# A change to a kernel

A Trainium2 kernel in raw Bass for eight cores. Each change is traced through the code before it is run; then its result is given, and at the end why.

## The inputs

From the reference program:

~~~python
kernel_name = 'mk_conv_preact_d2_conv_nhwc192_0cebe4'
~~~

The reference program's inputs, by name, type and shape, before any split over the cores:

~~~text
x: float32 [64, 56, 56, 192]
L0_conv_qkv_w: float32 [192, 576]
L0_conv_qkv_b: float32 [576]
L0_conv_proj_w: float32 [192, 192]
L0_conv_proj_b: float32 [192]
L0_conv_rel_table: float32 [169, 6]
L1_conv_w: float32 [3, 3, 1, 192]
L1_conv_b: float32 [192]
~~~

## The kernel

This version passes the check below. Parts that the changes do not touch are left out, as marked.

~~~python
import concourse.bass as bass
from concourse import mybir
from contextlib import ExitStack
CORES = 8
BATCH, HH, WW, CH = 64, 56, 56, 192
IMAGES = BATCH // CORES
WS, SHIFT, HEADS = 7, 3, 6
HD = CH // HEADS
STRIPS = HH // WS
WIN = WW // WS
L = WS * WS
TOK = WIN * L
PIX = HH * WW
ALL = IMAGES * STRIPS
MAIN = 128
TAIL = CH - MAIN
WP = 64
WN = 50
NX = 3
GROUP = CH // 32
EPS = 1e-5
LAG_STATS, LAG_NORM, LAG_SCORES, LAG_OUT, LAG_PROJ, LAG_CONV, LAG_TAIL = -10, -1, 1, 2, 3, 11, 12
XW = 60
MAIN_ROWS = 59
HALF = 28
TAIL_ROWS = 31
TAPS = (4, 0, 1, 2, 3, 5, 6, 7, 8)
MAIN_DRAIN, TAIL_DRAIN = 3, 2
CONSTS = 8
MAIN_STEP, TAIL_STEP = 2 * WS, 8
STEPS = STRIPS // 2
SHARES = 4
RING = 4
SCALE = float(HD) ** -0.5
def swin_conv_kernel(nc, x, wqkv, vecs, bias, mask, gavg, convw, ident_d, y_main, y_tail):
    f32, f32r = mybir.dt.float32, mybir.dt.float32r
    ALU, ACT, AX = mybir.AluOpType, mybir.ActivationFunctionType, mybir.AxisListType
    ctx = ExitStack()
    with ctx:
        def sb(name, shape, dt=f32):
            return ctx.enter_context(nc.sbuf_tensor(name, shape, dt))
        def sem(name):
            return ctx.enter_context(nc.semaphore(name))
        XS = PIX
        Xm = sb("Xm", [128, NX * XS])
        Xt = sb("Xt", [128, NX * XS // 2])
        x1m = sb("x1m", [128, 2 * MAIN_ROWS * XW])
        x1t = sb("x1t", [128, 2 * TAIL_ROWS * XW])
        XN = WIN * WP
        nm = sb("nm", [128, TOK])
        nt = sb("nt", [TAIL, TOK])
        xmh = sb("xmh", [128, 2, XN], f32r)
        xml = sb("xml", [128, 2, XN], f32r)
        xts = sb("xts", [128, 2, XN], f32r)
        qm = sb("qm", [128, 2, TOK])
        km = sb("km", [128, 2, TOK])
        qt = sb("qt", [TAIL, 2, TOK])
        kt = sb("kt", [TAIL, 2, TOK])
        V = sb("V", [128, 2, WIN, 3, 64])
# ... lines 60 to 62 left out
        rc = sb("rc", [128, 2, 2 * HEADS])
        P = sb("P", [128, 2, 4 * HEADS * 64])
        PT = sb("PT", [128, 2, 3 * 2 * L])
        omh = sb("omh", [128, TOK], f32r)
        oml = sb("oml", [128, TOK], f32r)
        ots = sb("ots", [128, TOK], f32r)
        ym = sb("ym", [128, 2, (MAIN_STEP + 1) * WW])
        yt = sb("yt", [128, 2, TAIL_STEP * WW])
        prod = sb("prod", [128, RING, TAIL_STEP * WW])
        b0 = prod[:, 0, 0:HEADS * L].rearrange("p (h j) -> p h j", j=L)
        mk = prod[:, 1, 0:4 * L].rearrange("p (a b j) -> p a b j", a=2, b=2)
        NW = 3 * CH
        NWP = NW + CH + TAIL
        wf = P[:, :, :].rearrange("p a b -> p (a b)")[:, 0:2 * NWP].rearrange("p (t c) -> p t c", t=2)
        wmh = sb("wmh", [128, NW + CH + TAIL], f32r)
        wml = sb("wml", [128, NW + CH + TAIL], f32r)
        wth = sb("wth", [128, NW + CH + TAIL], f32r)
        wtl = sb("wtl", [128, NW + CH + TAIL], f32r)
        vec = sb("vec", [128, 12])
        zeros = sb("zeros", [128, 2 * MAIN_ROWS])
        BM = sb("BM", [128, 2, 2, HEADS * L])
        G = sb("G", [128, 2, 256])
# ... lines 85 to 99 left out
        rs = sb("rs", [128, 2, 2])
# ... lines 101 to 106 left out
        def bank(name, n=1):
            return ctx.enter_context(nc.psum_tensor(name, [128, n, 512], f32))
        psS, psT, psO, psR = bank("psS", 3), bank("psT"), bank("psO", 2), bank("psR", 2)
        ST0 = 400
# ... lines 111 to 117 left out
        w_high = sem("w_high")
        w_low = sem("w_low")
# ... lines 120 to 122 left out
        p_clear = sem("p_clear")
# ... lines 124 to 129 left out
        x_stats = sem("x_stats")
        normed = sem("normed")
        high = sem("high")
        low_m = sem("low_m")
        low_t = sem("low_t")
        qk_done = sem("qk_done")
        v_done = sem("v_done")
# ... lines 137 to 142 left out
        centred = sem("centred")
# ... lines 144 to 150 left out
        o_high = sem("o_high")
        o_low = sem("o_low")
        proj_done = sem("proj_done")
# ... lines 154 to 157 left out
        gn_pow = [sem("gn1_pow"), sem("gn2_pow")]
# ... lines 159 to 165 left out
        GN_DVE = [9, 15]
        FIX = 12
        def upto(per, strip, part, last=ALL - 1):
            if strip < 0:
                return 0
            if strip > last:
                strip, part = last, per
            return strip * per + part
        def tok(v):
            return v.rearrange("p (w t) -> p w t", t=WP)[:, :, 0:L]
        def wt(v):
            return v.rearrange("p (w t) -> p w t", t=L)
        def xmain(n, r):
            return Xm[:, bass.ds((n % NX) * XS + r * TOK, TOK)]
        def xtail(n, r, p0=None, p1=None):
            p = 0 if r < STRIPS // 2 else 64
            p0, p1 = (p, p + 64) if p0 is None else (p0, p1)
            return Xt[p0:p1, bass.ds((n % NX) * (XS // 2) + r % (STRIPS // 2) * TOK, TOK)]
        def grid(buf, p0, p1, base, rows, r0, nr, c0, ncol):
            v = buf[p0:p1, bass.ds(base, rows * XW)]
            return v.rearrange("p (r c) -> p r c", c=XW)[:, r0:r0 + nr, c0:c0 + ncol]
        def x1main(n, r0, nr, c0, ncol):
            return grid(x1m, 0, 128, (n % 2) * (MAIN_ROWS * XW), MAIN_ROWS, r0, nr, c0, ncol)
        def x1tail(n, p0, p1, r0, nr, c0, ncol):
            return grid(x1t, p0, p1, (n % 2) * (TAIL_ROWS * XW), TAIL_ROWS, r0, nr, c0, ncol)
        def stage(t_img, r, lag):
            k = r - lag
            return t_img + k // STRIPS, k % STRIPS
        def live(n, r):
            return 0 <= n < IMAGES
        def streamed(n, r, until):
            return live(n, r) and not (n == IMAGES - 1 and r // 2 >= until)
        def main_rows(q):
            return MAIN_STEP + (q == STEPS - 1)
        def tail_rows(q):
            return min(TAIL_STEP, TAIL_ROWS - 2 - q * TAIL_STEP)
        def product(q, i):
            return prod[:, i % RING, 0:tail_rows(q) * WW]
        def step(n, r):
            return n * STEPS + r // 2
        LAST_STEP = IMAGES * STEPS - 1
        def closes(n, r):
            return r == STRIPS - 1 and live(n, r)
        def place(n, r, k):
            return (5 * gidx(n, r) + k) % 2
        def gidx(n, r):
            return n * STRIPS + r
        def parts(first, end, banks):
            return [(r, min(8, end - r), bank) for r, bank in zip(range(first, end, 8), banks)]
# ... lines 215 to 218 left out
        def drain_y(k):
            base = drain_at + sum(d[2] for d in drain_list[:k]) * WW
            return Xm[:, base:base + drain_list[k][2] * WW]
        def diagonal(is_tail, tap):
            base = diag_at + (9 * is_tail + tap) * 128
            return Xm[:, base:base + 128]
        def schedule(slot):
            for n in range(-2, IMAGES + 2):
                for r in range(STRIPS):
                    slot(n, r)
        vq, vk, vv, vpj, vcv = (vec[:, i:i + 2] for i in (0, 2, 4, 6, 8))
        block = ctx.enter_context(nc.Block())
        @block.sync
        def _(sp):
            half, quarter = PIX // 2, 4 * TOK
            sp.dma_start(Xm[:, 0:quarter], x[0, 0:128, 0:quarter]).then_inc(x_first[0], 16)
            for p0, c0 in ((0, 0), (64, half)):
                sp.dma_start(Xt[p0:p0 + 64, 0:half], x[0, 128:192, c0:c0 + half]).then_inc(x_first[1], 16)
            sp.dma_start(Xm[:, quarter:PIX], x[0, 0:128, quarter:PIX]).then_inc(x_first[2], 16)
            def slot(n, r):
                m = n + 2
                if r == 3 and 1 <= m < IMAGES:
                    if m == 1:
                        sp.wait_ge(consts, 16 * CONSTS)
                    else:
                        sp.wait_ge(x_loaded, 48 * (m - 1))
                    sp.wait_ge(resid, upto(4, gidx(m - NX, STRIPS - 1), 4))
                    load(m)
                cn, cr = stage(n, r, LAG_CONV)
                if cr % 2 and streamed(cn, cr, MAIN_DRAIN):
                    q = cr // 2
                    sp.wait_ge(conv_m, 8 * (step(cn, cr) + 1))
                    sp.dma_start(y_main[cn, :, q * MAIN_STEP * WW:(q * MAIN_STEP + main_rows(q)) * WW],
                                 ym[:, q % 2, 0:main_rows(q) * WW]).then_inc(stored[q % 2], 16)
                cn, cr = stage(n, r, LAG_TAIL)
                if cr % 2 and streamed(cn, cr, TAIL_DRAIN):
                    q = cr // 2
                    sp.wait_ge(conv_p, 8 * (step(cn, cr) + 1))
                    sp.dma_start(y_tail[cn, :, q * TAIL_STEP * WW:(q * TAIL_STEP + tail_rows(q)) * WW],
                                 yt[:, q % 2, 0:tail_rows(q) * WW]).then_inc(stored_t[q % 2], 16)
            def load(m):
                sp.dma_start(Xm[:, bass.ds((m % NX) * XS, PIX)], x[m, 0:128, :]).then_inc(x_loaded, 16)
                half = PIX // 2
                for p0, c0 in ((0, 0), (64, half)):
                    sp.dma_start(Xt[p0:p0 + 64, bass.ds((m % NX) * half, half)],
                                 x[m, 128:192, c0:c0 + half]).then_inc(x_loaded, 16)
            schedule(slot)
            for k, (is_tail, row, rows, _) in enumerate(drain_list):
                sp.wait_ge(drain_out, k + 1)
                dst = (y_tail if is_tail else y_main)[IMAGES - 1, :, row * WW:(row + rows) * WW]
                sp.dma_start(dst, drain_y(k)).then_inc(drain_stored, 16)
            for b in range(2):
                for sems, until in ((stored, MAIN_DRAIN), (stored_t, TAIL_DRAIN)):
                    steps_done = (IMAGES - 1) * STEPS + until
                    sp.wait_ge(sems[b], 16 * len(range(b, steps_done, 2)))
            sp.wait_ge(drain_stored, 16 * len(drain_list))
        @block.tensor
        def _(pe):
            mm = nc.tensor.matmul
            def split5(out, wc, rhs_m, rhs_ml, rhs_t, w_first):
                terms = ((wmh[:, wc], rhs_m), (wml[:, wc], rhs_m), (wmh[:, wc], rhs_ml),
                         (wth[:, wc], rhs_t), (wtl[:, wc], rhs_t))
                for i, (w, v) in enumerate(terms):
                    a, b = (w, v) if w_first else (v, w)
                    last = mm(out, a, b, start=(i == 0), stop=(i == 4))
                return last
            def fold():
                pe.wait_ge(consts, 16 * CONSTS)
                for tl, c0 in ((0, NW), (1, NW + 128)):
                    mm(psT[:, 0, ST0 + tl:ST0 + tl + 1], wf[:, 0, c0:c0 + 128], vv[:, 0:1], start=True, stop=False)
                    last = mm(psT[:, 0, ST0 + tl:ST0 + tl + 1], wf[0:64, 1, c0:c0 + 128], vv[0:64, 1:2], start=False, stop=True)
                last.then_inc(folded, 1)
            pe.wait_ge(groups_loaded, 16)
            pe.wait_ge(psum_clear, 1)
            def score(r, pair, w, hd):
                q, k = (qt, kt) if hd in (3, 4) else (qm, km)
                p, c0, col = 32 * (3 if hd == 5 else hd % 3), (pair * 2 + w) * L, (hd // 3 * 4 + pair) * L
                return mm(psS[64 * w:64 * w + L, hd % 3, col:col + L], q[p:p + 32, r % 2, c0:c0 + L],
                          k[p:p + 32, r % 2, c0:c0 + L], start=True, stop=True)
            def scores(n, r, h):
                g = gidx(n, r)
                if h == 0:
                    pe.wait_ge(biased, upto(4, g - 1, 4))
                else:
                    pe.wait_ge(biased, upto(4, g, 2))
                w0, w1, w2, w3 = [(pair, w) for pair in (2 * h, 2 * h + 1) for w in range(2)]
                for at, hd in ((w0, 2), (w0, 0), (w0, 1), (w1, 2), (w1, 0), (w1, 1), (w2, 2), (w2, 0), (w3, 2),
# ... lines 306 to 316 left out
            def transpose_probs(n, r, pair):
                g = gidx(n, r)
                if pair % 2 == 0:
                    pe.wait_ge(probs, upto(2, g, pair // 2 + 1))
                if pair:
                    pe.wait_ge(pt_out, upto(4, g, pair))
                for q in range(3):
                    c0 = (pair * HEADS + 2 * q) * 64
                    last = nc.tensor.transpose(psT[:, 0, q * 128:q * 128 + 128],
                                               P[:, r % 2, c0:c0 + 128], ident[:, :])
                last.then_inc(pt_done, 1)
            def attend(n, r, pair):
                g = gidx(n, r)
                if pair == 3:
                    pe.wait_ge(pt_out, upto(4, g, pair + 1))
                if pair == 0:
                    pe.wait_ge(resid, upto(4, g - 1, 4))
                for w in range(2):
                    wi = pair * 2 + w
                    for q in range(3):
                        out = psO[64 * (q % 2):64 * (q % 2) + 64, q // 2, wi * L:wi * L + L]
                        p0 = (q * 2 + w) * L
                        last = mm(out, V[:, r % 2, wi, q, :], PT[:, pair % 2, p0:p0 + L],
                                  start=True, stop=True)
                last.then_inc(av_done, 1)
            def qk(n, r, j):
                g = gidx(n, r)
                if j == 0:
                    pe.wait_ge(low_t, upto(1, g, 1))
                if j < 2:
                    pe.wait_ge(v_out, upto(8, g - 1, 4 * j + 4))
                else:
                    pe.wait_ge(qk_out, upto(4, g, 1))
                split5(psR[:, place(n, r, j), 0:WIN * WN], slice(128 * j, 128 * j + 128), even(xmh[:, r % 2, :]),
                       even(xml[:, r % 2, :]), even(xts[:, r % 2, :]), True).then_inc(qk_done, 1)
            def even(buf):
                return buf.rearrange("k (w t) -> k w t", t=WP)[:, :, 0:WN]
            def windows(buf, p):
                return buf[:, p * 2 * WP:(p + 1) * 2 * WP]
            def values(n, r, i):
                g = gidx(n, r)
                pe.wait_ge(qk_out, upto(4, g, 2 * i + 2))
                for pr in range(2):
                    p = 2 * i + pr
                    last = split5(psR[:, place(n, r, 3 + i), pr * CH:pr * CH + CH], slice(2 * CH, 3 * CH),
                                  windows(xmh[:, r % 2, :], p), windows(xml[:, r % 2, :], p),
                                  windows(xts[:, r % 2, :], p), False)
                last.then_inc(v_done, 1)
            def project(n, r, tl):
                g = gidx(n, r)
                if tl == 0:
                    pe.wait_ge(o_high, upto(2, g, 2))
                    pe.wait_ge(o_low, upto(2, g, 2))
                c0 = NW + 128 * tl
                split5(psO[:, tl, 0:TOK], slice(c0, c0 + 128), omh[:, :], oml[:, :], ots[:, :],
                       True).then_inc(proj_done, 1)
            def averages(k, n, i):
                src = t2[:, k, :] if i else mv[:, k, :, 0]
                pe.wait_ge(gn[k], upto(GN_DVE[k], n, (3 + k, 7 + k)[i], IMAGES - 1))
                for tl in range(2):
                    c0 = ST0 + 8 * k + 4 * i + tl
                    o = psS[:, 0, c0:c0 + 1]
                    mm(o, G[:, 0, 128 * tl:128 * tl + 128], src[:, 0:1], start=True, stop=False)
                    last = mm(o, G[:, 1, 128 * tl:128 * tl + 128], src[:, 1:2], start=False, stop=True)
                last.then_inc(gn_pe[k], 1)
            def slot(n, r):
                s, o, b, p = stage(n, r, LAG_SCORES), stage(n, r, LAG_OUT), (n, r), stage(n, r, LAG_PROJ)
                a1, a2 = stage(n, r, LAG_STATS + 1), stage(n, r, LAG_STATS + 2)
                p1 = stage(n, r, LAG_PROJ + 1)
                if (n, r) == (-1, STRIPS - 1):
                    fold()
                if (n, r) == (0, 0):
                    pe.wait_ge(w_low, 2)
                    pe.wait_ge(pool_ready, 1)
                    pe.wait_ge(bias_ready, 2)
                if (n, r) == (0, LAG_SCORES):
                    pe.wait_ge(p_clear, 1)
                if closes(*p1):
                    averages(1, p1[0], 1)
                if closes(*a1):
                    averages(0, a1[0], 0)
                if closes(*a2):
                    pe.wait_ge(gn[0], upto(GN_DVE[0], a2[0], 8, IMAGES - 1))
                if live(*s):
                    scores(*s, 0)
# ... lines 402 to 439 left out
            pe.wait_ge(pt_out, 4 * ALL)
            pe.wait_ge(resid, 4 * ALL)
            for k, (is_tail, row, rows, out) in enumerate(drain_list):
                if k == len(drain_main):
                    pe.wait_ge(diag_tail, 9)
                for i, tap in enumerate(TAPS):
                    if k == 0:
                        pe.wait_ge(diag_main, i + 1)
                    if is_tail:
                        v = x1tail(last_image, 0, 128, row + tap // 3, rows, tap % 3, WW)
# ... lines 450 to 454 left out
        def _(act):
            A = nc.scalar.activation
            act.dma_start(G[:, :, :], gavg).then_inc(groups_loaded, 16)
            for dst, src in ((vec[:, :], vecs), (wf[:, 0, :], wqkv[0:128, :]),
                             (wf[0:64, 1, :], wqkv[128:192, :]), (wf[64:128, 1, :], wqkv[128:192, :]),
                             (b0[:, :, :], bias), (mk[:, :, :, :], mask), (cw[:, :, :], convw),
                             (ident[:, :], ident_d)):
                act.dma_start(dst, src).then_inc(consts, 16)
            act.wait_ge(consts, 16 * CONSTS)
            A(wmh[:, :], wf[:, 0, :], ACT.Copy).then_inc(w_high, 1)
            A(wth[:, :], wf[:, 1, :], ACT.Copy).then_inc(w_high, 1)
            def normalise(n, r, tl):
                g = gidx(n, r)
                if r == 0 and tl == 0:
                    act.wait_ge(gn[0], upto(GN_DVE[0], n, GN_DVE[0], IMAGES - 1))
                    if n:
                        act.wait_ge(x_loaded, 48 * n)
                if tl == 0:
                    act.wait_ge(low_m, upto(1, g - 1, 1))
                    A(wt(nm[:, :]), wt(xmain(n, r)), ACT.Identity, scale=rs[:, 0, 0:1],
                      bias=nb1[:, 0:1]).then_inc(normed, 1)
                    return
                act.wait_ge(low_t, upto(1, g - 1, 1))
                p0 = 0 if r < STRIPS // 2 else 64
                A(wt(nt[:, :]), wt(xtail(n, r)), ACT.Identity, scale=rs[p0:p0 + 64, 0, 1:2],
                  bias=nb1[p0:p0 + 64, 1:2]).then_inc(normed, 1)
            def split(n, r, tl):
                g = gidx(n, r)
                act.wait_ge(normed, upto(2, g, tl + 1))
                if tl == 0:
                    act.wait_ge(v_done, upto(2, g - 2, 2))
                    A(tok(xmh[:, r % 2, :]), wt(nm[:, :]), ACT.Copy).then_inc(high, 1)
                    return
                A(tok(xts[0:64, r % 2, :]), wt(nt[:, :]), ACT.Copy).then_inc(high, 1)
            def win50(v):
                return v.rearrange("p (w t) -> p w t", t=WN)[:, :, 0:L]
            def evacuate_qk(n, r, j):
                g = gidx(n, r)
                act.wait_ge(qk_done, upto(3, g, j + 1))
                if j == 0:
                    act.wait_ge(s_done, upto(2, g - 2, 2))
                if j == 0:
                    A(wt(qm[:, r % 2, :]), win50(psR[:, place(n, r, j), 0:WIN * WN]), ACT.Identity, scale=SCALE,
                      bias=bq[:, 0:1]).then_inc(qk_out, 1)
                elif j == 1:
                    A(wt(km[:, r % 2, :]), win50(psR[:, place(n, r, j), 0:WIN * WN]), ACT.Identity, bias=vk[:, 0:1]).then_inc(qk_out, 1)
                else:
                    A(wt(qt[:, r % 2, :]), win50(psR[0:64, place(n, r, j), 0:WIN * WN]), ACT.Identity, scale=SCALE,
# ... lines 503 to 505 left out
            def evacuate_v(n, r, i):
                g = gidx(n, r)
                act.wait_ge(v_done, upto(2, g, i + 1))
                for w in range(2):
                    for odd in range(2):
                        src = psR[64 * w:64 * w + 64, place(n, r, 3 + i), 0:2 * CH].rearrange(
                            "p (a q e d) -> p a q e d", a=2, q=3, e=2)[:, :, :, odd, :]
                        dst = V[64 * odd:64 * odd + 64, r % 2, 4 * i + w:4 * i + w + 3:2, :,
                                32 * odd:32 * odd + 32]
                        A(dst, src, ACT.Copy).then_inc(v_out, 1)
            def exponentials(n, r, h):
                g = gidx(n, r)
                act.wait_ge(centred, upto(2, g, h + 1))
                dst = P[:, r % 2, h * 2 * HEADS * 64:(h + 1) * 2 * HEADS * 64].rearrange(
                    "p (s j) -> p s j", j=64)[:, :, 0:L]
                A(dst, sT[:, h, :, :].rearrange("p a (s j) -> p (a s) j", j=L),
                  ACT.Exp).then_inc(exped, 1)
            def evacuate_pt(n, r, pair):
                g = gidx(n, r)
                act.wait_ge(pt_done, upto(4, g, pair + 1))
                if pair > 1:
                    act.wait_ge(av_done, upto(4, g, pair - 1))
                src = psT[:, 0, 0:384].rearrange("p (s i) -> p s i", i=64)[:, :, 0:L]
                A(PT[:, pair % 2, :].rearrange("p (s i) -> p s i", i=L), src,
                  ACT.Copy).then_inc(pt_out, 1)
            def evacuate_o(n, r, tl):
                g = gidx(n, r)
                if tl == 0:
                    act.wait_ge(av_done, upto(4, g, 4))
                    act.wait_ge(proj_done, upto(2, g - 1, 2))
                    A(omh[:, :], psO[:, 0, 0:TOK], ACT.Copy).then_inc(o_high, 1)
                    return
                A(ots[0:64, :], psO[0:64, 1, 0:TOK], ACT.Copy).then_inc(o_high, 1)
            def first_tap(n, r):
                q = r // 2
                if q == 0:
                    act.wait_ge(fixed, FIX * (n + 1))
                if step(n, r) >= 2:
                    act.wait_ge(stored[q % 2], 16 * (step(n, r) // 2))
                y = ym[:, q % 2, 0:main_rows(q) * WW].rearrange("p (a b) -> p a b", b=WW)
                A(y, x1main(n, MAIN_STEP * q + TAPS[0] // 3, main_rows(q), TAPS[0] % 3, WW), ACT.Identity,
                  scale=weff[:, 0, TAPS[0]:TAPS[0] + 1], bias=b2[:, 0:1]).then_inc(conv_start, 1)
            def products(n, r, share):
                q, g = r // 2, step(n, r)
                def shifted(tap):
                    return x1tail(n, 0, 128, TAIL_STEP * q + tap // 3, tail_rows(q), tap % 3, WW)
                if share == 0 and q == 0:
                    act.wait_ge(fixed, FIX * (n + 1))
                if share == 0:
                    if g >= 2:
# ... lines 556 to 564 left out
            def slot(n, r):
# ... lines 566 to 601 left out
                    evacuate_o(*o, 1)
                if live(*s):
                    evacuate_pt(*s, 0)
                if live(*m):
                    split(*m, 0)
                if live(*s):
                    exponentials(*s, 1)
                if live(*m):
                    split(*m, 1)
                if live(*b):
                    evacuate_v(*b, 1)
            def main_diagonals():
                act.wait_ge(gn[1], GN_DVE[1] * IMAGES)
                for i, tap in enumerate(TAPS):
                    A(diagonal(False, tap), ident[:, :], ACT.Copy, scale=weff[:, 0, tap:tap + 1]).then_inc(diag_main, 1)
            schedule(slot)
            for k, (is_tail, _, rows, out) in enumerate(drain_list):
                act.wait_ge(drain_conv, k + 1)
                A(drain_y(k), out[:, 0:rows * WW], ACT.Identity,
                  bias=b2[:, int(is_tail):int(is_tail) + 1]).then_inc(drain_out, 1)
        @block.gpsimd
        def _(pool):
            TT = nc.gpsimd.tensor_tensor
            nc.gpsimd.memset(V[:, :, :, :, :], 0.0)
            for buf in (xmh, xml, xts):
                spare = buf[:, :, :].bitcast(f32).rearrange("p b (w t) -> p (b w) t", t=WP)[:, :, L:WP]
                nc.gpsimd.memset(spare, 0.0)
            for b in range(2):
                nc.gpsimd.memset(x1main(b, 54, 1, 0, XW), 0.0)
                nc.gpsimd.memset(x1tail(b, 0, 128, 26, 5, 0, XW), 0.0)
            nc.gpsimd.memset(half[:, :], -0.5).then_inc(pool_ready, 1)
            def tables():
                pool.wait_ge(consts, 16 * CONSTS)
                for row in range(2):
                    for col in range(2):
                        last = TT(BM[:, row, col, :].rearrange("p (h j) -> p h j", j=L), b0[:, :, :],
                                  mk[:, row, col, :].unsqueeze(1).to_broadcast([128, HEADS, L]), ALU.add)
                last.then_inc(bias_table, 1)
                pool.wait_ge(w_low, 2)
                pool.wait_ge(folded, 1)
                for b in range(2):
                    last = nc.gpsimd.memset(P[:, b, :].rearrange("p (s j) -> p s j", j=64)[:, :, L:64], 0.0)
                last.then_inc(p_clear, 1)
            def per_head(v):
                return v.unsqueeze(2).to_broadcast([128, 2 * HEADS, L])
            def centre(n, r, h):
                g = gidx(n, r)
                pool.wait_ge(maxed, upto(2, g, h + 1))
                v = sT[:, h, :, :].rearrange("p a (s j) -> p (a s) j", j=L)
                TT(v, v, per_head(mx[:, h, :]), ALU.subtract).then_inc(centred, 1)
            def normalise(n, r, h):
                g = gidx(n, r)
                pool.wait_ge(recip, upto(2, g, h + 1))
                v = P[:, r % 2, h * 2 * HEADS * 64:(h + 1) * 2 * HEADS * 64].rearrange(
                    "p (s j) -> p s j", j=64)[:, :, 0:L]
                TT(v, v, per_head(rc[:, h, :]), ALU.mult).then_inc(probs, 1)
            def low(n, r):
                g = gidx(n, r)
                pool.wait_ge(high, upto(2, g, 1))
                TT(tok(xml[:, r % 2, :]), wt(nm[:, :]), tok(xmh[:, r % 2, :].bitcast(f32)), ALU.subtract).then_inc(low_m, 1)
            def low_tail(n, r):
                g = gidx(n, r)
                pool.wait_ge(high, upto(2, g, 2))
                pool.wait_ge(low_m, upto(1, g, 1))
                TT(tok(xts[64:128, r % 2, :]), wt(nt[:, :]), tok(xts[0:64, r % 2, :].bitcast(f32)), ALU.subtract).then_inc(low_t, 1)
                pool.wait_ge(low_t, upto(1, g, 1))
            def add_products(n, r, share):
                q, g = r // 2, step(n, r)
                acc = yt[:, q % 2, 0:tail_rows(q) * WW]
                for i in (2 * share, 2 * share + 1):
                    pool.wait_ge(prods, 9 * g + i + 2)
                    if i:
                        pool.wait_ge(conv_p, 8 * g + i)
                    TT(acc, acc, product(q, i), ALU.add).then_inc(conv_p, 1)
            def power(k, n):
                pool.wait_ge(gn[k], upto(GN_DVE[k], n, 8 + k, IMAGES - 1))
                if n == 0 and k == 0:
                    pool.wait_ge(pool_ready, 1)
                if k == 0:
                    pool.wait_ge(normed, upto(2, gidx(n - 1, STRIPS - 1), 2))
                TT(rs[:, k, :], gve[:, k, :], half[:, :], ALU.pow).then_inc(gn_pow[k], 1)
            def slot(n, r):
                s, m, c = stage(n, r, LAG_SCORES), stage(n, r, LAG_NORM), stage(n, r, LAG_TAIL)
# ... lines 685 to 697 left out
                if closes(*a1):
                    power(0, a1[0])
                if live(*m):
                    low(*m)
                    low_tail(*m)
                if live(*s):
                    normalise(*s, 1)
# ... lines 705 to 708 left out
        def _(dve):
            v_ = nc.vector
            v_.memset(zeros[:, :], 0.0)
            v_.memset(psS[:, :, 0:WIN * L], 0.0).then_inc(psum_clear, 1)
            dve.wait_ge(psum_clear, 1)
            def setup():
                dve.wait_ge(pool_ready, 1)
                dve.wait_ge(w_high, 2)
                v_.tensor_tensor(wml[:, :], wf[:, 0, :], wmh[:, :].bitcast(f32), ALU.subtract).then_inc(w_low, 1)
                v_.tensor_tensor(wtl[:, :], wf[:, 1, :], wth[:, :].bitcast(f32), ALU.subtract).then_inc(w_low, 1)
                v_.tensor_scalar(bq[:, :], vq, SCALE, None, ALU.mult).then_inc(bias_ready, 1)
                v_.reduce_sum(wsum[:, :], cw[:, :, :], AX.X)
            def setup_projection():
                dve.wait_ge(folded, 1)
                v_.tensor_tensor(bp[:, :], psT[:, 0, ST0:ST0 + 2], vpj, ALU.add).then_inc(bias_parts, 1)
                dve.wait_ge(bias_parts, 1)
                v_.tensor_tensor(bpc[:, :], bp[:, :], vcv, ALU.add).then_inc(bias_ready, 1)
# ... lines 726 to 740 left out
            def add_bias(n, r, h):
                g = gidx(n, r)
                dve.wait_ge(s_done, upto(2, g, h + 1))
                if g == 0:
                    dve.wait_ge(bias_table, 1)
                row = int(r == STRIPS - 1)
                table = BM[:, row, 0:1, :].to_broadcast([128, 2, HEADS * L]) if h == 0 else BM[:, row, :, :]
                for h0, h1, c0 in ((0, 3, 2 * h * L), (3, 6, (4 + 2 * h) * L)):
                    out, tab = (v[:, :, h0 * L:h1 * L].rearrange("p a (s j) -> p a s j", j=L)
                                for v in (sT[:, h, :, :], table))
                    src = psS[:, 0:h1 - h0, c0:c0 + 2 * L].rearrange("p s (a j) -> p a s j", a=2)
                    v_.tensor_tensor(out, src, tab, ALU.add).then_inc(biased, 1)
            def maxima(n, r, h):
                g = gidx(n, r)
                dve.wait_ge(biased, upto(4, g, 2 * h + 2))
                v_.reduce_max(mx[:, h, :], sT[:, h, :, :].rearrange("p a (s j) -> p (a s) j", j=L),
                              AX.X).then_inc(maxed, 1)
            def sums(n, r, h):
                g = gidx(n, r)
                dve.wait_ge(exped, upto(2, g, h + 1))
                src = P[:, r % 2, h * 2 * HEADS * 64:(h + 1) * 2 * HEADS * 64].rearrange(
                    "p (s j) -> p s j", j=64)[:, :, 0:L]
                v_.reduce_sum(sm[:, h, :], src, AX.X).then_inc(summed, 1)
            def reciprocals(n, r, h):
                g = gidx(n, r)
                dve.wait_ge(summed, upto(2, g, h + 1))
                if h == 0:
                    dve.wait_ge(probs, upto(2, g - 1, 2))
                v_.reciprocal(rc[:, h, :], sm[:, h, :]).then_inc(recip, 1)
            def o_lows(n, r, tl):
                g = gidx(n, r)
                dve.wait_ge(o_high, upto(2, g, tl + 1))
                if tl == 0:
                    v_.tensor_tensor(oml[:, :], psO[:, 0, 0:TOK], omh[:, :].bitcast(f32), ALU.subtract).then_inc(o_low, 1)
                    return
                v_.tensor_tensor(ots[64:128, :], psO[0:64, 1, 0:TOK], ots[0:64, :].bitcast(f32),
                                 ALU.subtract).then_inc(o_low, 1)
            def residual(n, r, tl):
                g = gidx(n, r)
                dve.wait_ge(proj_done, upto(2, g, tl + 1))
                if r == 0 and tl == 0:
                    dve.wait_ge(conv_m, upto(8, step(n - 2, STRIPS - 1), 8, LAST_STEP))
                    dve.wait_ge(prods, upto(9, step(n - 2, STRIPS - 1), 9, LAST_STEP))
                r0 = WS * r
                cut = 53 - r0 if r == STRIPS - 1 else WS
                def win(v, a0, a1):
                    return v.rearrange("p (w a b) -> p w a b", a=WS, b=WS)[:, :, a0:a1, :]
                def rows(v):
                    return v.rearrange("p a (w b) -> p w a b", b=WS)
                def part(tile_, a0, a1):
                    if tile_ == 0:
                        dst = x1main(n, 1 + r0 + a0 + (a0 >= cut), a1 - a0, 4, WW)
                        src, xin = psO[:, 0, 0:TOK], xmain(n, r)
                    else:
                        up = r < STRIPS // 2
                        row = 1 + r0 + a0 + (a0 >= cut) - (0 if up else HALF)
                        dst = x1tail(n, 0 if up else 64, 64 if up else 128, row, a1 - a0, 4, WW)
                        src, xin = psO[0:64, 1, 0:TOK], xtail(n, r)
                    return v_.tensor_tensor(rows(dst), win(src, a0, a1), win(xin, a0, a1), ALU.add)
                if cut < WS:
                    part(tl, 0, cut).then_inc(resid, 1)
                    part(tl, cut, WS).then_inc(resid, 1)
                else:
                    part(tl, 0, WS).then_inc(resid, 2)
# ... lines 805 to 820 left out
            def norm_gather(k, n):
                dve.wait_ge(gn[k], upto(GN_DVE[k], n - 1, GN_DVE[k], IMAGES - 1))
                dve.wait_ge((x_stats, x1_stats)[k], upto(2, gidx(n, STRIPS - 1), 2))
                v_.tensor_copy(tick[:, k:k + 1], zeros[:, 0:1]).then_inc(gn[k], 1)
                if k == 0:
                    v_.bn_aggr(mv[:, 0, 0, :], st1[:, 0, :, :]).then_inc(gn[k], 1)
                    v_.bn_aggr(mv[:, 0, 1, :], st1[:, 1, 0:STRIPS // 2, :]).then_inc(gn[k], 1)
                else:
                    v_.bn_aggr(mv[:, 1, 0, :], st2[:, 0, 0:9, :]).then_inc(gn[k], 1)
                    v_.bn_aggr(mv[:, 1, 1, :], st2[:, 1, 0:5, :]).then_inc(gn[k], 1)
                    dve.wait_ge(gn[k], upto(GN_DVE[k], n, 3, IMAGES - 1))
                    v_.tensor_tensor(mv[:, 1, :, 0], mv[:, 1, :, 0], bp[:, :], ALU.add).then_inc(gn[k], 1)
            def norm_mean(k, n):
                c0 = ST0 + 8 * k
                dve.wait_ge(gn_pe[k], upto(2, n, 1, IMAGES - 1))
                v_.tensor_tensor(dv[:, k, :], mv[:, k, :, 0], psS[:, 0, c0:c0 + 2], ALU.subtract).then_inc(gn[k], 1)
                v_.tensor_copy(gme[:, k, :], psS[:, 0, c0:c0 + 2]).then_inc(gn[k], 1)
                dve.wait_ge(gn[k], upto(GN_DVE[k], n, 4 + k, IMAGES - 1))
                v_.tensor_tensor(t2[:, k, :], dv[:, k, :], dv[:, k, :], ALU.mult).then_inc(gn[k], 1)
                dve.wait_ge(gn[k], upto(GN_DVE[k], n, 6 + k, IMAGES - 1))
                v_.tensor_tensor(t2[:, k, :], t2[:, k, :], mv[:, k, :, 1], ALU.add).then_inc(gn[k], 1)
            def norm_var(k, n):
                c0 = ST0 + 8 * k
                dve.wait_ge(gn_pe[k], upto(2, n, 2, IMAGES - 1))
                v_.tensor_scalar(gve[:, k, :], psS[:, 0, c0 + 4:c0 + 6], EPS, None, ALU.add).then_inc(gn[k], 1)
# ... lines 846 to 863 left out
            def pads(n):
                def fill(dst, rows, cols, tl, p0=0):
                    z = zeros[p0:128, 0:rows * cols].rearrange("p (r c) -> p r c", c=cols)
                    v_.tensor_scalar(dst, z, mfill[p0:128, tl:tl + 1], None, ALU.add).then_inc(fixed, 1)
                R, C = MAIN_ROWS, TAIL_ROWS
# ... lines 869 to 888 left out
            def convolve(n, r, i):
                q, g = r // 2, step(n, r)
                y = ym[:, q % 2, 0:main_rows(q) * WW].rearrange("p (a b) -> p a b", b=WW)
                tap = TAPS[i]
                v = x1main(n, MAIN_STEP * q + tap // 3, main_rows(q), tap % 3, WW)
                if i == 1:
                    dve.wait_ge(conv_start, g + 1)
                else:
                    dve.wait_ge(conv_m, 8 * g + i - 1)
                v_.scalar_tensor_tensor(out=y, in0=v, scalar=weff[:, 0, tap:tap + 1], in1=y,
                                        op0=ALU.mult, op1=ALU.add).then_inc(conv_m, 1)
            def slot(n, r):
# ... lines 901 to 949 left out
                if streamed(*c, MAIN_DRAIN):
                    convolve(*c, c[1] % 2 * 4 + 3)
                if live(*o):
                    o_lows(*o, 0)
                    o_lows(*o, 1)
                if streamed(*c, MAIN_DRAIN):
                    convolve(*c, c[1] % 2 * 4 + 4)
                if live(*s):
# ... lines 958 to 962 left out
            def tail_diagonals():
                dve.wait_ge(gn[1], GN_DVE[1] * IMAGES)
                for tap in range(9):
                    v_.tensor_scalar(diagonal(True, tap), ident[:, :], weff[:, 1, tap:tap + 1], None,
                                     ALU.mult).then_inc(diag_tail, 1)
            schedule(slot)
_SHAPES = [(IMAGES, 128, MAIN_ROWS * WW - 2 * WW), (IMAGES, 128, (TAIL_ROWS - 2) * WW)]
def kernel(x, L0_conv_qkv_w, L0_conv_qkv_b, L0_conv_proj_w, L0_conv_proj_b, L0_conv_rel_table,
# ... lines 971 to 983 left out
    wqkv = _np.concatenate([_np.asarray(L0_conv_qkv_w)[:, order], pw, pw[:, 128:]], axis=1)
    def tiles(v, twice=True):
        v = _np.asarray(v)
        return _np.stack([v[:128], _np.concatenate([v[128:], v[128:]])], axis=1)
    qb = _np.asarray(L0_conv_qkv_b)
    vecs = _np.concatenate([tiles(qb[:CH][by_head]), tiles(qb[CH:2 * CH][by_head]), tiles(qb[2 * CH:]),
                            tiles(L0_conv_proj_b), tiles(L1_conv_b), _np.zeros((128, 2), f)], axis=1)
# ... lines 991 to 1007 left out
    same = (grp[:, None] == grp[None, :]).astype(f) / f(GROUP)
    same = _np.concatenate([same, same[:, 128:]], axis=1)
# ... lines 1010 to 1016 left out
    for name, a in (("x", xw[0]), ("wqkv", wqkv), ("vecs", vecs), ("bias", bias), ("mask", mask),
# ... lines 1018 to 1020 left out
        args.append(nc.dram_tensor(f"in_{name}", a.shape, _mybir.dt.from_np(a.dtype), kind="ExternalInput").ap())
    for i, shape in enumerate(_SHAPES):
        args.append(nc.dram_tensor(f"out_{i}", shape, _mybir.dt.float32, kind="ExternalOutput").ap())
# ... lines 1024 to 1032 left out
~~~

## The check

Each version is built for the chip and then run in the instruction-level simulator with its race detector on. The run must end, and the outputs must be finite and agree with the reference within bounds. A version can fail by a data race, a semaphore race, a deadlock, NaN or inf, wrong values, a read of memory that it has not written, or a refusal by the build. The simulator fills memory that was never written with NaN and refuses most reads of bytes that still belong to an earlier tile.

## Change 1, to the kernel above

~~~diff
--- before.py
+++ after.py
@@ -47,10 +47,8 @@
         x1m = sb("x1m", [128, 2 * MAIN_ROWS * XW])
         x1t = sb("x1t", [128, 2 * TAIL_ROWS * XW])
         XN = WIN * WP
-        nm = sb("nm", [128, TOK])
+        xn = sb("xn", [128, 2, XN])
         nt = sb("nt", [TAIL, TOK])
-        xmh = sb("xmh", [128, 2, XN], f32r)
-        xml = sb("xml", [128, 2, XN], f32r)
         xts = sb("xts", [128, 2, XN], f32r)
         qm = sb("qm", [128, 2, TOK])
         km = sb("km", [128, 2, TOK])
@@ -63,8 +61,7 @@
         rc = sb("rc", [128, 2, 2 * HEADS])
         P = sb("P", [128, 2, 4 * HEADS * 64])
         PT = sb("PT", [128, 2, 3 * 2 * L])
-        omh = sb("omh", [128, TOK], f32r)
-        oml = sb("oml", [128, TOK], f32r)
+        om = sb("om", [128, TOK])
         ots = sb("ots", [128, TOK], f32r)
         ym = sb("ym", [128, 2, (MAIN_STEP + 1) * WW])
         yt = sb("yt", [128, 2, TAIL_STEP * WW])
@@ -73,9 +70,8 @@
         mk = prod[:, 1, 0:4 * L].rearrange("p (a b j) -> p a b j", a=2, b=2)
         NW = 3 * CH
         NWP = NW + CH + TAIL
-        wf = P[:, :, :].rearrange("p a b -> p (a b)")[:, 0:2 * NWP].rearrange("p (t c) -> p t c", t=2)
-        wmh = sb("wmh", [128, NW + CH + TAIL], f32r)
-        wml = sb("wml", [128, NW + CH + TAIL], f32r)
+        wf = P[:, :, :].rearrange("p a b -> p (a b)")[:, 0:NWP]
+        wm = sb("wm", [128, NW + CH + TAIL])
         wth = sb("wth", [128, NW + CH + TAIL], f32r)
         wtl = sb("wtl", [128, NW + CH + TAIL], f32r)
         vec = sb("vec", [128, 12])
@@ -130,7 +126,6 @@
         x_stats = sem("x_stats")
         normed = sem("normed")
         high = sem("high")
-        low_m = sem("low_m")
         low_t = sem("low_t")
         qk_done = sem("qk_done")
         v_done = sem("v_done")
@@ -275,18 +270,17 @@
         @block.tensor
         def _(pe):
             mm = nc.tensor.matmul
-            def split5(out, wc, rhs_m, rhs_ml, rhs_t, w_first):
-                terms = ((wmh[:, wc], rhs_m), (wml[:, wc], rhs_m), (wmh[:, wc], rhs_ml),
-                         (wth[:, wc], rhs_t), (wtl[:, wc], rhs_t))
+            def mixed(out, wc, rhs_m, rhs_t, w_first):
+                terms = ((wm[:, wc], rhs_m), (wth[:, wc], rhs_t), (wtl[:, wc], rhs_t))
                 for i, (w, v) in enumerate(terms):
                     a, b = (w, v) if w_first else (v, w)
-                    last = mm(out, a, b, start=(i == 0), stop=(i == 4))
+                    last = mm(out, a, b, start=(i == 0), stop=(i == 2))
                 return last
             def fold():
                 pe.wait_ge(consts, 16 * CONSTS)
                 for tl, c0 in ((0, NW), (1, NW + 128)):
-                    mm(psT[:, 0, ST0 + tl:ST0 + tl + 1], wf[:, 0, c0:c0 + 128], vv[:, 0:1], start=True, stop=False)
-                    last = mm(psT[:, 0, ST0 + tl:ST0 + tl + 1], wf[0:64, 1, c0:c0 + 128], vv[0:64, 1:2], start=False, stop=True)
+                    mm(psT[:, 0, ST0 + tl:ST0 + tl + 1], wm[:, c0:c0 + 128], vv[:, 0:1], start=True, stop=False)
+                    last = mm(psT[:, 0, ST0 + tl:ST0 + tl + 1], wf[0:64, c0:c0 + 128], vv[0:64, 1:2], start=False, stop=True)
                 last.then_inc(folded, 1)
             pe.wait_ge(groups_loaded, 16)
             pe.wait_ge(psum_clear, 1)
@@ -342,13 +336,14 @@
             def qk(n, r, j):
                 g = gidx(n, r)
                 if j == 0:
+                    pe.wait_ge(normed, upto(2, g, 1))
                     pe.wait_ge(low_t, upto(1, g, 1))
                 if j < 2:
                     pe.wait_ge(v_out, upto(8, g - 1, 4 * j + 4))
                 else:
                     pe.wait_ge(qk_out, upto(4, g, 1))
-                split5(psR[:, place(n, r, j), 0:WIN * WN], slice(128 * j, 128 * j + 128), even(xmh[:, r % 2, :]),
-                       even(xml[:, r % 2, :]), even(xts[:, r % 2, :]), True).then_inc(qk_done, 1)
+                mixed(psR[:, place(n, r, j), 0:WIN * WN], slice(128 * j, 128 * j + 128), even(xn[:, r % 2, :]),
+                      even(xts[:, r % 2, :]), True).then_inc(qk_done, 1)
             def even(buf):
                 return buf.rearrange("k (w t) -> k w t", t=WP)[:, :, 0:WN]
             def windows(buf, p):
@@ -358,18 +353,16 @@
                 pe.wait_ge(qk_out, upto(4, g, 2 * i + 2))
                 for pr in range(2):
                     p = 2 * i + pr
-                    last = split5(psR[:, place(n, r, 3 + i), pr * CH:pr * CH + CH], slice(2 * CH, 3 * CH),
-                                  windows(xmh[:, r % 2, :], p), windows(xml[:, r % 2, :], p),
-                                  windows(xts[:, r % 2, :], p), False)
+                    last = mixed(psR[:, place(n, r, 3 + i), pr * CH:pr * CH + CH], slice(2 * CH, 3 * CH),
+                                 windows(xn[:, r % 2, :], p), windows(xts[:, r % 2, :], p), False)
                 last.then_inc(v_done, 1)
             def project(n, r, tl):
                 g = gidx(n, r)
                 if tl == 0:
                     pe.wait_ge(o_high, upto(2, g, 2))
-                    pe.wait_ge(o_low, upto(2, g, 2))
+                    pe.wait_ge(o_low, upto(1, g, 1))
                 c0 = NW + 128 * tl
-                split5(psO[:, tl, 0:TOK], slice(c0, c0 + 128), omh[:, :], oml[:, :], ots[:, :],
-                       True).then_inc(proj_done, 1)
+                mixed(psO[:, tl, 0:TOK], slice(c0, c0 + 128), om[:, :], ots[:, :], True).then_inc(proj_done, 1)
             def averages(k, n, i):
                 src = t2[:, k, :] if i else mv[:, k, :, 0]
                 pe.wait_ge(gn[k], upto(GN_DVE[k], n, (3 + k, 7 + k)[i], IMAGES - 1))
@@ -386,7 +379,7 @@
                 if (n, r) == (-1, STRIPS - 1):
                     fold()
                 if (n, r) == (0, 0):
-                    pe.wait_ge(w_low, 2)
+                    pe.wait_ge(w_low, 1)
                     pe.wait_ge(pool_ready, 1)
                     pe.wait_ge(bias_ready, 2)
                 if (n, r) == (0, LAG_SCORES):
@@ -455,14 +448,13 @@
         def _(act):
             A = nc.scalar.activation
             act.dma_start(G[:, :, :], gavg).then_inc(groups_loaded, 16)
-            for dst, src in ((vec[:, :], vecs), (wf[:, 0, :], wqkv[0:128, :]),
-                             (wf[0:64, 1, :], wqkv[128:192, :]), (wf[64:128, 1, :], wqkv[128:192, :]),
+            for dst, src in ((vec[:, :], vecs), (wm[:, :], wqkv[0:128, :]),
+                             (wf[0:64, :], wqkv[128:192, :]), (wf[64:128, :], wqkv[128:192, :]),
                              (b0[:, :, :], bias), (mk[:, :, :, :], mask), (cw[:, :, :], convw),
                              (ident[:, :], ident_d)):
                 act.dma_start(dst, src).then_inc(consts, 16)
             act.wait_ge(consts, 16 * CONSTS)
-            A(wmh[:, :], wf[:, 0, :], ACT.Copy).then_inc(w_high, 1)
-            A(wth[:, :], wf[:, 1, :], ACT.Copy).then_inc(w_high, 1)
+            A(wth[:, :], wf, ACT.Copy).then_inc(w_high, 1)
             def normalise(n, r, tl):
                 g = gidx(n, r)
                 if r == 0 and tl == 0:
@@ -470,21 +462,18 @@
                     if n:
                         act.wait_ge(x_loaded, 48 * n)
                 if tl == 0:
-                    act.wait_ge(low_m, upto(1, g - 1, 1))
-                    A(wt(nm[:, :]), wt(xmain(n, r)), ACT.Identity, scale=rs[:, 0, 0:1],
+                    act.wait_ge(v_done, upto(2, g - 2, 2))
+                    A(tok(xn[:, r % 2, :]), wt(xmain(n, r)), ACT.Identity, scale=rs[:, 0, 0:1],
                       bias=nb1[:, 0:1]).then_inc(normed, 1)
                     return
                 act.wait_ge(low_t, upto(1, g - 1, 1))
                 p0 = 0 if r < STRIPS // 2 else 64
                 A(wt(nt[:, :]), wt(xtail(n, r)), ACT.Identity, scale=rs[p0:p0 + 64, 0, 1:2],
                   bias=nb1[p0:p0 + 64, 1:2]).then_inc(normed, 1)
-            def split(n, r, tl):
-                g = gidx(n, r)
-                act.wait_ge(normed, upto(2, g, tl + 1))
-                if tl == 0:
-                    act.wait_ge(v_done, upto(2, g - 2, 2))
-                    A(tok(xmh[:, r % 2, :]), wt(nm[:, :]), ACT.Copy).then_inc(high, 1)
-                    return
+            def split(n, r):
+                g = gidx(n, r)
+                act.wait_ge(normed, upto(2, g, 2))
+                act.wait_ge(v_done, upto(2, g - 2, 2))
                 A(tok(xts[0:64, r % 2, :]), wt(nt[:, :]), ACT.Copy).then_inc(high, 1)
             def win50(v):
                 return v.rearrange("p (w t) -> p w t", t=WN)[:, :, 0:L]
@@ -533,7 +522,7 @@
                 if tl == 0:
                     act.wait_ge(av_done, upto(4, g, 4))
                     act.wait_ge(proj_done, upto(2, g - 1, 2))
-                    A(omh[:, :], psO[:, 0, 0:TOK], ACT.Copy).then_inc(o_high, 1)
+                    A(om[:, :], psO[:, 0, 0:TOK], ACT.Copy).then_inc(o_high, 1)
                     return
                 A(ots[0:64, :], psO[0:64, 1, 0:TOK], ACT.Copy).then_inc(o_high, 1)
             def first_tap(n, r):
@@ -602,12 +591,10 @@
                     evacuate_o(*o, 1)
                 if live(*s):
                     evacuate_pt(*s, 0)
-                if live(*m):
-                    split(*m, 0)
                 if live(*s):
                     exponentials(*s, 1)
                 if live(*m):
-                    split(*m, 1)
+                    split(*m)
                 if live(*b):
                     evacuate_v(*b, 1)
             def main_diagonals():
@@ -623,8 +610,8 @@
         def _(pool):
             TT = nc.gpsimd.tensor_tensor
             nc.gpsimd.memset(V[:, :, :, :, :], 0.0)
-            for buf in (xmh, xml, xts):
-                spare = buf[:, :, :].bitcast(f32).rearrange("p b (w t) -> p (b w) t", t=WP)[:, :, L:WP]
+            for buf in (xn[:, :, :], xts[:, :, :].bitcast(f32)):
+                spare = buf.rearrange("p b (w t) -> p (b w) t", t=WP)[:, :, L:WP]
                 nc.gpsimd.memset(spare, 0.0)
             for b in range(2):
                 nc.gpsimd.memset(x1main(b, 54, 1, 0, XW), 0.0)
@@ -637,7 +624,7 @@
                         last = TT(BM[:, row, col, :].rearrange("p (h j) -> p h j", j=L), b0[:, :, :],
                                   mk[:, row, col, :].unsqueeze(1).to_broadcast([128, HEADS, L]), ALU.add)
                 last.then_inc(bias_table, 1)
-                pool.wait_ge(w_low, 2)
+                pool.wait_ge(w_low, 1)
                 pool.wait_ge(folded, 1)
                 for b in range(2):
                     last = nc.gpsimd.memset(P[:, b, :].rearrange("p (s j) -> p s j", j=64)[:, :, L:64], 0.0)
@@ -655,14 +642,16 @@
                 v = P[:, r % 2, h * 2 * HEADS * 64:(h + 1) * 2 * HEADS * 64].rearrange(
                     "p (s j) -> p s j", j=64)[:, :, 0:L]
                 TT(v, v, per_head(rc[:, h, :]), ALU.mult).then_inc(probs, 1)
-            def low(n, r):
-                g = gidx(n, r)
-                pool.wait_ge(high, upto(2, g, 1))
-                TT(tok(xml[:, r % 2, :]), wt(nm[:, :]), tok(xmh[:, r % 2, :].bitcast(f32)), ALU.subtract).then_inc(low_m, 1)
             def low_tail(n, r):
                 g = gidx(n, r)
-                pool.wait_ge(high, upto(2, g, 2))
-                pool.wait_ge(low_m, upto(1, g, 1))
+                s = stage(n, r, LAG_SCORES - LAG_NORM)
+                if live(*s):
+                    pool.wait_ge(centred, upto(2, gidx(*s), 2))
+                if closes(*stage(n, r, LAG_STATS + 1 - LAG_NORM)):
+                    pool.wait_ge(gn_pow[0], upto(1, stage(n, r, LAG_STATS + 1 - LAG_NORM)[0], 1))
+                if g == 1:
+                    pool.wait_ge(p_clear, 1)
+                pool.wait_ge(high, upto(1, g, 1))
                 TT(tok(xts[64:128, r % 2, :]), wt(nt[:, :]), tok(xts[0:64, r % 2, :].bitcast(f32)), ALU.subtract).then_inc(low_t, 1)
                 pool.wait_ge(low_t, upto(1, g, 1))
             def add_products(n, r, share):
@@ -698,7 +687,6 @@
                 if closes(*a1):
                     power(0, a1[0])
                 if live(*m):
-                    low(*m)
                     low_tail(*m)
                 if live(*s):
                     normalise(*s, 1)
@@ -713,9 +701,8 @@
             dve.wait_ge(psum_clear, 1)
             def setup():
                 dve.wait_ge(pool_ready, 1)
-                dve.wait_ge(w_high, 2)
-                v_.tensor_tensor(wml[:, :], wf[:, 0, :], wmh[:, :].bitcast(f32), ALU.subtract).then_inc(w_low, 1)
-                v_.tensor_tensor(wtl[:, :], wf[:, 1, :], wth[:, :].bitcast(f32), ALU.subtract).then_inc(w_low, 1)
+                dve.wait_ge(w_high, 1)
+                v_.tensor_tensor(wtl[:, :], wf, wth[:, :].bitcast(f32), ALU.subtract).then_inc(w_low, 1)
                 v_.tensor_scalar(bq[:, :], vq, SCALE, None, ALU.mult).then_inc(bias_ready, 1)
                 v_.reduce_sum(wsum[:, :], cw[:, :, :], AX.X)
             def setup_projection():
@@ -767,12 +754,9 @@
                 if h == 0:
                     dve.wait_ge(probs, upto(2, g - 1, 2))
                 v_.reciprocal(rc[:, h, :], sm[:, h, :]).then_inc(recip, 1)
-            def o_lows(n, r, tl):
-                g = gidx(n, r)
-                dve.wait_ge(o_high, upto(2, g, tl + 1))
-                if tl == 0:
-                    v_.tensor_tensor(oml[:, :], psO[:, 0, 0:TOK], omh[:, :].bitcast(f32), ALU.subtract).then_inc(o_low, 1)
-                    return
+            def o_lows(n, r):
+                g = gidx(n, r)
+                dve.wait_ge(o_high, upto(2, g, 2))
                 v_.tensor_tensor(ots[64:128, :], psO[0:64, 1, 0:TOK], ots[0:64, :].bitcast(f32),
                                  ALU.subtract).then_inc(o_low, 1)
             def residual(n, r, tl):
@@ -950,8 +934,7 @@
                 if streamed(*c, MAIN_DRAIN):
                     convolve(*c, c[1] % 2 * 4 + 3)
                 if live(*o):
-                    o_lows(*o, 0)
-                    o_lows(*o, 1)
+                    o_lows(*o)
                 if streamed(*c, MAIN_DRAIN):
                     convolve(*c, c[1] % 2 * 4 + 4)
                 if live(*s):
~~~

### Trace

1. The hunks, in order.
- `nm`, `xmh`, `xml` go. `xn [128, 2, XN]` fp32 is added.
- `omh`, `oml` become `om` fp32.
- `wf` becomes one 832-column view of `P`. `wmh`, `wml` become `wm` fp32.
- Semaphore `low_m` goes.
- `split5` becomes `mixed` (3 terms). `fold` reads `wm` and the 2-D `wf`.
- `qk` adds a `normed` wait. `values` and `project` use `mixed`, and `o_low` is counted 1 per strip.
- PE waits `w_low` 1.
- ACT loads `wm` and `wf`, with one Copy for `wth`. `normalise` writes `xn`. `split` has only the tail and counts `high` once. `evacuate_o` writes `om`.
- The Pool memset list changes. `tables` waits `w_low` 1. `low` goes. `low_tail` gains waits on `centred`, `gn_pow[0]` and `p_clear`.
- DVE `setup` waits `w_high` 1 and makes only `wtl`. `o_lows` has only the tail.

2. Constants and loads. Does `consts` still reach 16 * 8? The DMAs are `vec`, `wm`, `wf[0:64]`, `wf[64:128]`, `b0`, `mk`, `cw` and `ident`, which is eight, so 128. `NWP` is 576 + 192 + 64 = 832, the width of `wm`, `wth` and `wtl`. `P` has 2 * 1536 = 3072 columns, so `wf` is inside it. `wf[0:64]` and `wf[64:128]` fill every partition before `A(wth[:, :], wf, ...)`, which follows `act.wait_ge(consts, ...)`.

3. Can `P` be overwritten while `wf` is still read? The readers are the ACT Copy, the DVE subtract and `fold`. DVE waits `w_high` 1 and then increments `w_low`. Pool waits `w_low` 1 and `folded` 1 before its memsets of `P`. The `tensor_scalar` for `bq` carries `bias_ready`, so `w_low` counts only the `wtl` subtract. Scores start after PE waits `p_clear`, and exponentials follow scores through `centred`. All three readers are closed off.

4. Does PE have its weights? `fold` waits `consts` before touching `wm`, and it is issued at slot (-1, 7), ahead of `qk` at (0, 0). `wtl` and `wth` come under `w_low` 1, since the subtract that raises it ran after `w_high`.

5. Is every matmul legal in type? Term 1 is `wm` with `xn` or `om`, both fp32. Terms 2 and 3 are f32r with f32r. `fold` has fp32 with fp32. One group mixes fp32 and f32r passes, but each writes the same fp32 PSUM region. The Trainium skill's PSUM page makes accumulation depend on the bits of the bank and quadrant and not on the operand type: `start=(i == 0)` clears once, and the other two add. `stop=(i == 2)` falls on the third of three terms. In `values`, `pr` = 1 starts a new group at columns 192 to 383 after group `pr` = 0 has finished, so the cleared bits cost nothing.

6. Do the terms still make the whole product? Main is w*x in fp32. `wqkv[128:192]` is in both halves of `wth` and `wtl`, while `xts` has high in 0:64 and low in 64:128. So `wth`·`xts` + `wtl`·`xts` gives (wh + wl)(xh + xl). The value is unchanged apart from rounding.

7. `xn` slots. The writer is ACT `normalise` tl 0 into `r % 2`, after `v_done` >= 2(g-2)+2. For g = 0 and 1 the target is 0. For g = 2 it is 2, so both `values` of g 0 are done. For g = 63 it is 124. STRIPS is 8, so `r % 2` equals g % 2. PE matmuls complete in program order, so the `qk` reads of g-2 are done too. Can ACT block itself here? m is slot k+1, so the wait names strip k-1, and ACT's own `evacuate_v(*b, 1)` closed slot k-1 after the same `v_done` value. It is already met.

8. Reader side of `xn`. `qk` waits `normed` >= 2g+1. ACT is a strict FIFO and raises it at tl 0 first, so 2g+1 means the main tile. `low_t` >= g+1 also implies `high`, which implies `normed` 2g+2. Columns 49 of each window are read by `even`, and 49 to 63 by `windows`. Pool's memset over `xn[:, :, :]` covers L:WP in both buffers, and PE waits `pool_ready` at (0, 0). The ACT writes are in 0:L, disjoint. No unwritten column is left.

9. `xts` and `nt`. `split` waits `normed` 2g+2 and `v_done` for g-2 before writing 0:64. Pool's earlier read of 0:64 was followed by `low_t`, for which ACT waits (g-1) in `normalise` tl 1. Pool writes 64:128 after `high` >= g+1, thus after the same `v_done`. `nt` is rewritten only after `low_t` g. These orders hold without `low_m`.

10. `high` counts: one increment per strip and one waiter, `upto(1, g, 1)`: 1, 2, ..., 64. The final strip matches.

11. Does Pool's `centred` wait name something issued later? Inside `low_tail`, s = stage(m, 2) = slot k-1, the same s as in the slot, needing 2g_s+2. The call of `centre(*s, 1)` is in left-out slot lines. However, ACT issues `exponentials(*s, 1)`, which needs that count, before the tail split, in the old version too, and `low_tail` already waited for that split. Hence the new wait asks for something the `high` wait already required.

12. `gn_pow[0]`: LAG_STATS + 1 - LAG_NORM is -8. From m = slot+1 it gives slot+9, which is a1. When a1 is (n, 7), `power(0, a1[0])` stands directly before `low_tail` and raises the count to n+1, the awaited value. For n = 1, m is (0, 7); `power` waits `normed` 16, which ACT raises before `split`, with no need of this `low_tail`. No cycle.

13. `p_clear` at g = 1: this runs in slot (0, 0). The call of `tables` is in left-out lines of Pool's slot. PE needs `p_clear` at (0, 1), one slot later, so a call in Pool's slot (0, 1) would make Pool wait on itself. The printed lines do not show that. The inputs of `tables` (`consts`, `w_low`, `folded`) come by (-1, 7), so the clear can be made in time. This remains the least certain place.

14. Output path. `om` and `ots[0:64]` are rewritten after `proj_done` 2g. DVE waits `o_high` 2g+2, reads psO bank 1 after ACT has left it, and raises `o_low` to g+1. `project` waits both before it writes either bank. ACT and DVE never read bank 1 together. DVE's read of `ots[0:64]` at g-1 precedes that projection.

15. Loads of x: `Xm` is read by `normalise`, which reaches `resid` through `normed`, `qk`, and the projection. SP's wait on `resid` still covers it. Rewriting `rs` is covered by `power`'s unchanged `normed` wait.

16. Names and space: the printed lines keep no use of `low_m`, `nm`, `xmh`, `omh` or `wmh`. SBUF shrinks.

17. Weighing: no fault follows from the printed lines. The riskiest new access is ACT writing `xn[:, r % 2, :]` directly while PE may read it; `act.wait_ge(v_done, upto(2, g - 2, 2))` closes it. The residual doubt is the place of `tables` against the `p_clear` wait. The forecast is that the version passes.

Verdict before the run: it passes the check (chance of passing: 85 in 100).

### Result

The version passed the check. It also gave the right result on a Trainium2 chip.

## Why change 1 passed

A near version failed with a data race:

~~~text
RaceCondition: Serialization hazard (Pool instruction with Q7 core 4 writing SBUF partitions 64-79 then Pool instruction with Q7 core 0 writing SBUF partitions 64-79): the earlier instruction is Pool instruction #21 and engine Pool is only synchronized with Pool instructions through #15 when the current instruction issues; two Q7 cores both reading, or both writing, the same 16 SBUF partitions at the same time can corrupt data and hang the Pool engine (seen on trn2 hardware). Make the Pool engine wait for the earlier instruction's completion before it issues the current one.
Earlier instruction:
[cut]
~~~

From that version to this one:

~~~diff
--- before.py
+++ after.py
@@ -645,4 +645,11 @@
             def low_tail(n, r):
                 g = gidx(n, r)
+                s = stage(n, r, LAG_SCORES - LAG_NORM)
+                if live(*s):
+                    pool.wait_ge(centred, upto(2, gidx(*s), 2))
+                if closes(*stage(n, r, LAG_STATS + 1 - LAG_NORM)):
+                    pool.wait_ge(gn_pow[0], upto(1, stage(n, r, LAG_STATS + 1 - LAG_NORM)[0], 1))
+                if g == 1:
+                    pool.wait_ge(p_clear, 1)
                 pool.wait_ge(high, upto(1, g, 1))
                 TT(tok(xts[64:128, r % 2, :]), wt(nt[:, :]), tok(xts[0:64, r % 2, :].bitcast(f32)), ALU.subtract).then_inc(low_t, 1)
~~~

The tightest place is Pool's write in `low_tail`, `TT(tok(xts[64:128, ...` . It starts at partition 64, so its core 0 writes 64-79. A 128-partition Pool instruction such as `centre`, `power` or the memset of `P` has core 4 there. The rule comes from the message: two Q7 cores must not both write the same 16 partitions unless Pool has waited for the earlier instruction. The Trainium skill's GPSIMD page adds that consecutive Pool instructions are no barrier between cores.

In the passing kernel before the change, `low` ran just before, and `pool.wait_ge(low_m, upto(1, g, 1))` made Pool wait for it, and so for what each core had done earlier. The change removes both. The near version put nothing in their place and raced: core 4, then core 0, both writing 64-79, with Pool synchronized only through #15 while the earlier one is #21. This version waits on `centred`, on `gn_pow[0]` when a `power` stands in front, and on `p_clear` at `g == 1`. The message does not name the pair. The `P` memset before `low_tail` at `g == 1` is likely, because `high` already implies `centred` through the exponentials, and the added wait on `gn_pow[0]` first applies at g 7, long after instruction #21. Which of the three waits alone would suffice was not run.

The trace in hindsight. The forecast was right. Steps 7 and 8 close the `xn` hand-off, but the Pool core hazard was never tested: steps 11 to 13 examine the three new waits only for deadlock and never ask what they protect. Step 9 drops `low_m` after data orders alone, missing its second role. Step 17 is false in "The riskiest new access is ACT writing `xn[:, r % 2, :]`": the place that broke in the near version is Pool's `xts[64:128, ...]` write after 128-partition Pool writes. The other counts recompute: 832, 128, 124, 16. Step 13 rested on left-out lines for where `tables` is called; the pass settles that the `p_clear` wait does not hang.

To carry over. When a change removes a Pool instruction together with the wait that followed it, check whether that wait also separated earlier Pool writes from a later Pool instruction whose operand starts at another partition, so that different Q7 cores write the same 16 partitions.
